# A change to a kernel

A Trainium2 kernel in raw Bass. Each change is traced through the code before it is run; then its result is given, and at the end why.

## The inputs

The reference program's inputs, by name, type and shape:

~~~text
x: float32 [6250, 160]
src: int32 [100000]
dst: int32 [100000]
edge_attr_10: float32 [100000, 10]
edge_attr_12: float32 [100000, 12]
edge_attr_3: float32 [100000, 3]
edge_attr_4: float32 [100000, 4]
edge_attr_64: float32 [100000, 64]
edge_attr_8: float32 [100000, 8]
node_vec1: float32 [6250, 1]
node_vec1_n2: float32 [6250, 1]
node_vec1_n3: float32 [6250, 1]
L0_gnn_W_sc0: float32 [64, 64]
L0_gnn_W_sc1: float32 [32, 32]
L0_gnn_W_l1_0: float32 [64, 64]
L0_gnn_W_l1_1: float32 [32, 32]
L0_gnn_W_fc1: float32 [12, 100]
L0_gnn_W_fc2: float32 [100, 192]
L0_gnn_W_l2_0: float32 [96, 64]
L0_gnn_W_l2_1: float32 [96, 32]
L1_gnn_Ws_sc_a: float32 [64, 64]
L1_gnn_Wv_sc_a: float32 [32, 32]
L1_gnn_Ws_sc_c: float32 [64, 64]
L1_gnn_Wv_sc_c: float32 [32, 32]
L1_gnn_Ws_l1_a: float32 [64, 64]
L1_gnn_Wv_l1_a: float32 [32, 32]
L1_gnn_Ws_l1_c: float32 [64, 64]
L1_gnn_Wv_l1_c: float32 [32, 32]
L1_gnn_W_fc1: float32 [10, 100]
L1_gnn_W_fc2: float32 [100, 192]
L1_gnn_Ws_l2_a: float32 [96, 96]
L1_gnn_Wv_l2_a: float32 [96, 96]
L1_gnn_Ws_l2_c: float32 [96, 96]
L1_gnn_Wv_l2_c: float32 [96, 96]
L1_gnn_Ws_l3: float32 [96, 64]
L1_gnn_Wv_l3: float32 [96, 32]
L2_gnn_W_skip0: float32 [64, 96]
L2_gnn_W_skip1: float32 [32, 32]
L2_gnn_W_nl0: float32 [64, 64]
L2_gnn_W_nl1: float32 [32, 32]
L2_gnn_W_fc1: float32 [64, 64]
L2_gnn_W_fc2: float32 [64, 224]
L2_gnn_W_out_s: float32 [96, 96]
L2_gnn_W_out_v: float32 [128, 32]
L3_gnn_sc_w0: float32 [64, 64]
L3_gnn_sc_w1: float32 [32, 32]
L3_gnn_lin1_w0: float32 [64, 64]
L3_gnn_lin1_w1: float32 [32, 32]
L3_gnn_fc_w1: float32 [8, 64]
L3_gnn_fc_w2: float32 [64, 192]
L3_gnn_lin2_w0: float32 [96, 64]
L3_gnn_lin2_w1: float32 [96, 32]
L3_gnn_lin3_w: float32 [96, 1]
~~~

## The kernel

This version passes the check below. Parts that the changes do not touch are left out, as marked.

~~~python
from contextlib import ExitStack
import numpy as np
import concourse.bass as bass
from concourse import mybir
F32 = mybir.dt.float32
I32 = mybir.dt.int32
BF16 = mybir.dt.bfloat16
U16 = mybir.dt.uint16
ALU = mybir.AluOpType
ACT = mybir.ActivationFunctionType
N = 6250
E = 100000
D = 160
BN = 123
NB = 51
NPAD = BN * NB
LAST = N - (NB - 1) * BN
EC = 782
EPAD = 128 * EC
NOKEY = NPAD - 1
G = 4
GE = 128 * G
NG = 252
ROWS = EPAD + GE
RA, RB = 36, 72
CHA, CHB = 34, 16
NCHA = EC // CHA
SB0, SB1 = 102, 144
SBU = (1, 1, 1, 1)
NT0 = 49
SLOOP = NT0 * sum(SBU)
assert SB0 + 2 * SLOOP + 2 * SB1 == EC and EC % CHA == 0
BLK, LAG = 4, 10
NEV, SKB = 5, 8
ND, KT = 13, 3
NBK = -(-NB // BLK)
def chunks(c0, n):
    return [(c, min(CHB, c0 + n - c)) for c in range(c0, c0 + n, CHB)]
BCH = [chunks(0, SB0), chunks(SB0 + SLOOP, SB1), chunks(SB0 + 2 * SLOOP + SB1, SB1)]
BL0 = [SB0, SB0 + SLOOP + SB1]
MAGIC = 12582912.0
C_S, C_X = float(np.sin(np.pi / 8)), float(np.cos(np.pi / 8))
R3 = float(np.sqrt(3.0))
LAYERS = [
    dict(t="A", kf=12, c0=0, hid=100, wn=192, vb=96, ch=128, nch=3, scale=float(1 / np.sqrt(12.0)), fn=ACT.Silu),
    dict(t="A", kf=10, c0=12, hid=100, wn=192, vb=96, ch=128, nch=3, scale=1.0, fn=ACT.Silu),
    dict(t="B", kf=64, c0=0, hid=64, wn=224, vb=128, ch=120, nch=4, scale=1.0, fn=ACT.Relu),
    dict(t="A", kf=8, c0=22, hid=64, wn=192, vb=96, ch=128, nch=3, scale=float(1 / np.sqrt(8.0)), fn=ACT.Silu),
]
YC, SRCC, LOCC = 30, 34, 35
SHC, DSTC, LOCB, POSC = 64, 69, 70, 71
_INS = [
# ... lines 53 to 61 left out
def program(nc, A, out):
    ctx = ExitStack()
    with ctx:
        def sb(name, shape, dt=F32):
            return ctx.enter_context(nc.sbuf_tensor(name, shape, dt))
        def sem(name):
            return ctx.enter_context(nc.semaphore(name))
        TA = nc.dram_tensor("TA", (ROWS, RA), F32).ap()
        TB = nc.dram_tensor("TB", (ROWS, RB), F32).ap()
        PB = nc.dram_tensor("PB", (EPAD, RB - 64), F32).ap()
        HT = nc.dram_tensor("HT", (NPAD, D), F32).ap()
        SC = nc.dram_tensor("SC", (NPAD, 192), F32).ap()
        X = sb("X", [BN, NB, D])
        ACC = sb("ACC", [128, NB * 4 * BN])
        WK = sb("WK", [128, 11736])
        NP = WK[:, 8704:11736]
        PS = ctx.enter_context(nc.psum_tensor("PS", [128, 4096], F32))
        ident = sb("ident", [128, 128])
        iota1 = sb("iota1", [128, BN])
        ZZ, Z3 = sb("ZZ", [BN, 2, NB]), sb("Z3", [BN, NB])
        Z1, Z2 = ZZ[:, 0, :], ZZ[:, 1, :]
        SA, SCC = sb("SA", [BN, NB]), sb("SCC", [BN, NB])
        STT = sb("STT", [BN, NB, 6])
        MV = sb("MV", [BN, NB, 2])
        VE, RS, NM = sb("VE", [BN, NB]), sb("RS", [BN, NB]), sb("NM", [BN, NB])
        ANG, KK, SN, CS = sb("ANG", [BN, NB]), sb("KK", [BN, NB]), sb("SN", [BN, NB]), sb("CS", [BN, NB])
        TI = [sb("TIA", [64, 256], I32), sb("TIB", [64, 256], I32)]
        BKO = [sb("BKOA", [128, 256]), sb("BKOB", [128, 256])]
        NIF = sb("NIF", [1, 1])
        NI = [sb("NIA", [1, 1], I32), sb("NIB", [1, 1], I32)]
        FLG = sb("FLG", [1, 1], I32)
        WS = [sb("WS0", [64, 128]), sb("WS1", [128, 128]), sb("WS2", [64, 160]), sb("WS3", [64, 128])]
        KV = [sb("KV0", [96, 192]), sb("KV1", [96, 2, 192]), sb("KV2", [96, 192]), sb("KV3", [96, 192])]
        F1 = [sb(f"F1_{l}", [p["kf"], p["hid"]]) for l, p in enumerate(LAYERS)]
        FB = [sb(f"FB{l}", [6 * p["kf"], p["hid"]], BF16) if l != 2 else None for l, p in enumerate(LAYERS)]
        at3 = {0: (24512, 24662), 1: (24762, 24912), 3: (23860, 25012)}
        FP3, FR = {}, {}
        for l, (a3, ar) in at3.items():
            nf, hid = LAYERS[l]["kf"], LAYERS[l]["hid"]
            FP3[l] = [ACC[0:nf, a3 + i * hid // 2:a3 + (i + 1) * hid // 2].bitcast(BF16) for i in range(3)]
            FR[l] = ACC[0:nf, ar:ar + hid]
        identb = sb("identb", [128, 128], BF16)
        F2 = [sb(f"F2_{l}", [p["hid"], p["wn"]]) for l, p in enumerate(LAYERS)]
        OS = [ACC[0:96, 24000 + o:24000 + o + n] for o, n in ((0, 64), (64, 128), (192, 96), (288, 64))]
        OV = [ACC[0:p, 24352 + o:24352 + o + n] for o, n, p in ((0, 32, 96), (32, 64, 96), (96, 32, 128), (128, 32, 96))]
        OS[1], OV[1] = (t.rearrange("p (a n) -> p a n", a=2) for t in (OS[1], OV[1]))
        WO = [sb(f"WO{l}", [p["ch"], p["nch"], (160, 320, 192, 160)[l]]) for l, p in enumerate(LAYERS)]
        L3W = sb("L3W", [96, 1])
        ZERO = sb("ZERO", [128, 1])
        RSC = sb("RSC", [128, 2])
        def wk(a, n, p=128):
            return WK[0:p, a:a + n]
        keyA, keyB = wk(0, EC).bitcast(I32), wk(EC, EC).bitcast(I32)
        nxt = wk(2 * EC, EC).bitcast(I32)
        rec = wk(3 * EC, EC)
# ... lines 117 to 119 left out
        PX = ACC[:, 0:EC * (RB - 64)].rearrange("p (c f) -> p c f", f=RB - 64)
        zero = wk(8 * EC, G * RB)
        masks = ACC[:, 0:NB * 391].bitcast(BF16).rearrange("p (b c) -> p b c", c=EC)
        tb0 = NB * 391
        kf, bq, cum, pos = (ACC[:, tb0 + i * EC:tb0 + (i + 1) * EC] for i in range(4))
        bb = ACC[:, tb0 + 4 * EC:tb0 + 4 * EC + 391].bitcast(BF16)
        z16 = ACC[:, tb0 + 4 * EC + 391:tb0 + 4 * EC + 782].bitcast(BF16)
        LT, ONE = NP[:, 0:128], NP[:, 128:256]
        CNT, INC, OFF = (NP[:, 256 + i * NB:256 + (i + 1) * NB] for i in range(3))
        CF = NP[:, 410:411]
        GI, CMP, BASF = NP[:, 640:896], NP[0:NB, 896:1152], NP[:, 1152:1408]
        GRP, DD, DDB, NGF = NP[0:NB, 411:412], NP[0:NB, 412:413], NP[0:NB, 1408:1536], NP[0:1, 413:414]
        ICC = NP[0:NB, 414:415]
        at = 0
        def take(n, p=128):
            nonlocal at
            v = WK[0:p, at:at + n]
            at += n
            return v
        TT = [take(G * RB) for _ in range(4)]
        GB = [take(G * D).rearrange("p (t f) -> p t f", t=G) for _ in range(2)]
        ET = [take(GE) for _ in range(2)]
        HH = [take(GE) for _ in range(2)]
        OH = [take(G * BN).rearrange("p (t f) -> p t f", t=G) for _ in range(2)]
        MS = [take(G * 480) for _ in range(2)]
# ... lines 145 to 151 left out
        assert at <= 11736, at
        twf = tw.rearrange("p t c f -> p (t c f)")
        XS = [twf[:, i * 144:(i + 1) * 144].bitcast(BF16).rearrange("p (t f) -> p t f", t=G) for i in range(4)]
        XR = twf[:, 576:624].rearrange("p (t f) -> p t f", t=G)
        SL = [tx.rearrange("p t c f -> p (t c f)")[:, u * RB:(u + 2) * RB] for u in range(4)]
# ... lines 157 to 162 left out
        EVL = [EV0, EV1, EV1, EV1]
        SK = [WK[0:BN, 4480 + i * SKB * 192:4480 + (i + 1) * SKB * 192].rearrange("p (j d) -> p j d", j=SKB) for i in range(2)]
        OUTB = WK[0:BN, 0:NB * D].rearrange("p (j d) -> p j d", j=NB)
        SB = 10
        SK3 = [WK[0:BN, NB * D + i * SB * D:NB * D + (i + 1) * SB * D].rearrange("p (j d) -> p j d", j=SB) for i in range(2)]
        OO = [WK[0:BN, 2432 + i * 192:2624 + i * 192] for i in range(2)]
        SG = [WK[0:BN, 2816 + i * 96:2912 + i * 96] for i in range(2)]
        FP = [WK[0:BN, 3008 + i * 160:3168 + i * 160] for i in range(2)]
        hz = [WK[0:BN, 3328 + i * 320:3648 + i * 320] for i in range(2)]
        RW = [NP[0:96, 1856 + i * 96:1952 + i * 96] for i in range(4)]
        RWT = [NP[0:96, 2368 + i * 96:2464 + i * 96] for i in range(4)]
        RW3s, RW3v = NP[0:96, 2880:2944], NP[0:96, 2944:2976]
        def bank(i, n=512, p=128):
            return PS[0:p, i * 512:i * 512 + n]
        psW = [PS[:, i * 1024:(i + 1) * 1024].rearrange("p (t f) -> p t f", t=G) for i in range(2)]
        psH, psT = bank(4), bank(5)
        psTb = bank(5).bitcast(BF16)
        psA = [bank(6), bank(7)]
        psN = [bank(0), bank(1)]
        psO = [bank(i) for i in (2, 3, 0, 1)]
        psC = [bank(4), bank(5)]
        nT, nR = [bank(4), bank(5)], [bank(6), bank(7)]
        s_key, s_x, s_ld, s_w, s_ws, s_sh = (sem(n) for n in ("s_key", "s_x", "s_ld", "s_w", "s_ws", "s_sh"))
        s_g, s_gm = sem("s_g"), sem("s_gm")
        s_d, s_a, s_p = sem("s_d"), sem("s_a"), sem("s_p")
        s_zf = sem("s_zf")
        s_cn, s_cp, s_pos, s_bk = sem("s_cn"), sem("s_cp"), sem("s_pos"), sem("s_bk")
        s_sq, s_sqd, s_shd = sem("s_sq"), sem("s_sqd"), sem("s_shd")
        s_fl, s_gc, s_gi, s_gd, s_gq, s_rk = (sem(n) for n in ("s_fl", "s_gc", "s_gi", "s_gd", "s_gq", "s_rk"))
        s_nx, s_tb, s_free, s_tab = sem("s_nx"), sem("s_tb"), sem("s_free"), sem("s_tab")
# ... lines 193 to 206 left out
        class Edge:
            def __init__(self, l):
                self.L = [sem(f"e{l}_L{i}") for i in range(4)]
                self.G = [sem(f"e{l}_G{i}") for i in range(2)]
                self.T, self.E, self.F1, self.S, self.F2, self.M, self.A, self.V, self.D, self.N = (
                    sem(f"e{l}_{n}") for n in ("T", "E", "F1", "S", "F2", "M", "A", "V", "D", "N"))
        EG = [Edge(l) for l in range(4)]
        block = ctx.enter_context(nc.Block())
        NKEYS = 2
        loads = []
        def kron(l, a, col, W):
            t = KV[l][:, a, :] if l == 1 else KV[l][:, :]
            for c in range(3):
                loads.append((t[32 * c:32 * c + 32, col + 32 * c:col + 32 * c + 32], W))
        w = A
        loads += [(WS[0][:, 0:64], w["L0_gnn_W_l1_0"]), (WS[0][:, 64:128], w["L0_gnn_W_sc0"])]
        kron(0, 0, 0, w["L0_gnn_W_l1_1"])
        kron(0, 0, 96, w["L0_gnn_W_sc1"])
        for a, s in enumerate("ac"):
            loads += [(WS[1][64 * a:64 * a + 64, 0:64], w[f"L1_gnn_Ws_l1_{s}"]),
                      (WS[1][64 * a:64 * a + 64, 64:128], w[f"L1_gnn_Ws_sc_{s}"])]
            kron(1, a, 0, w[f"L1_gnn_Wv_l1_{s}"])
            kron(1, a, 96, w[f"L1_gnn_Wv_sc_{s}"])
            loads += [(RW[a], w[f"L1_gnn_Ws_l2_{s}"]), (RW[2 + a], w[f"L1_gnn_Wv_l2_{s}"])]
        loads += [(RW3s, w["L1_gnn_Ws_l3"]), (RW3v, w["L1_gnn_Wv_l3"])]
        loads += [(WS[2][:, 0:64], w["L2_gnn_W_nl0"]), (WS[2][:, 64:160], w["L2_gnn_W_skip0"])]
        kron(2, 0, 0, w["L2_gnn_W_nl1"])
        kron(2, 0, 96, w["L2_gnn_W_skip1"])
        loads += [(WS[3][:, 0:64], w["L3_gnn_lin1_w0"]), (WS[3][:, 64:128], w["L3_gnn_sc_w0"])]
        kron(3, 0, 0, w["L3_gnn_lin1_w1"])
        kron(3, 0, 96, w["L3_gnn_sc_w1"])
        for l, n in enumerate(("L0_gnn_W_fc", "L1_gnn_W_fc", "L2_gnn_W_fc", "L3_gnn_fc_w")):
            loads += [(F1[l][:, :], w[n + "1"]), (F2[l][:, :], w[n + "2"])]
        loads += [(OS[0], w["L0_gnn_W_l2_0"]), (OV[0], w["L0_gnn_W_l2_1"]),
                  (OS[2], w["L2_gnn_W_out_s"]), (OV[2], w["L2_gnn_W_out_v"]),
                  (OS[3], w["L3_gnn_lin2_w0"]), (OV[3], w["L3_gnn_lin2_w1"]),
                  (L3W[:, :], w["L3_gnn_lin3_w"])]
        places = []
        for l, p in enumerate(LAYERS):
            ns = 96 if l == 2 else 64
            for a in range(2 if l == 1 else 1):
                o_s = OS[l][:, a, :] if l == 1 else OS[l]
                o_v = OV[l][:, a, :] if l == 1 else OV[l]
                blocks = [(0, 96, a * 160, ns, o_s)]
                blocks += [(96 + c * p["vb"], p["vb"], a * 160 + ns + 32 * c, 32, o_v) for c in range(3)]
                for f0, m, col, nn, src in blocks:
                    for k in range(p["nch"]):
                        x0, x1 = max(f0, k * p["ch"]), min(f0 + m, (k + 1) * p["ch"])
                        if x0 < x1:
                            places.append((WO[l][x0 - k * p["ch"]:x1 - k * p["ch"], k, col:col + nn],
                                           src[x0 - f0:x1 - f0, :]))
        def ended(lo, t):
            j = t - 1 if lo == 2 else t
            return j // BLK if 0 <= j < NB and (j % BLK == BLK - 1 or j == NB - 1) else None
        for l in (0, 1, 3):
            nf = LAYERS[l]["kf"]
            for i, k in enumerate((0, 1, 2, 0, 1, 0)):
                places.append((FB[l][nf * i:nf * (i + 1), :], FP3[l][k]))
        def htile(l, j):
            return slice(j * BN, (j + 1) * BN)
        def stored(ln, j):
            k = j % NEV
            return 16 * sum((2 if x >= 2 else 1) * sum(1 for y in range(j if x == ln else NB) if y % NEV == k)
                            for x in range(ln + 1))
        def all_stored(ln):
            return [16 * sum((2 if x >= 2 else 1) * sum(1 for y in range(NB) if y % NEV == k) for x in range(ln + 1))
                    for k in range(NEV)]
        def store(eng, ln, j):
            ev, sm = EVL[ln][j % NEV], s_hd[j % NEV]
            eng.wait_ge(s_ev, ln * NB + j + 1)
            eng.dma_start(HT[htile(ln, j), :], ev[:, 0:160]).then_inc(sm, 16)
            if ln >= 2:
                k = 192 if ln == 2 else 160
                eng.dma_start(SC[htile(ln, j), 0:k], ev[:, 160:160 + k]).then_inc(sm, 16)
        @block.sync
        def _(eng):
# ... lines 283 to 289 left out
            with nc.allow_non_contiguous_dma(reason="small strided weights"):
                for d, s in loads:
                    eng.dma_start(d, s).then_inc(s_w, 16)
                eng.dma_start(sh, A["e3"].rearrange("(p c) f -> p c f", p=128)).then_inc(s_sh, 16)
# ... lines 294 to 309 left out
            def rows_b(t, c, m, sm):
                st = t[:, 0:m * RB].rearrange("p (c f) -> p c f", f=RB)
                eng.dma_start(st[:, :, 0:64], ev[:, c:c + m, :] if isinstance(c, int) else ev[:, bass.ds(c, m), :])\
                   .then_inc(sm, 16)
                eng.dma_start(st[:, :, 64:RB], pv[:, c:c + m, :] if isinstance(c, int) else pv[:, bass.ds(c, m), :])\
                   .then_inc(sm, 16)
# ... lines 316 to 320 left out
            eng.wait_ge(s_wz, 5)
            for d, o in places:
                eng.dma_start(d, o).then_inc(s_wo, 16)
            def put(j):
                eng.wait_ge(s_xo, NB * 3 + j + 1)
                r = BN if j < NB - 1 else LAST
                eng.dma_start(out[j * BN:j * BN + r, :], X[0:r, j, :]).then_inc(s_out, 16)
            for l, p in enumerate(LAYERS):
                e, b = EG[l], 0 if p["t"] == "A" else 1
                R, T = (RA, TA) if b == 0 else (RB, TB)
# ... lines 331 to 338 left out
                def load(i, u):
                    eng.wait_ge(e.M, i * 4 + (u + 1))
                    eng.wait_ge(e.N, i * 4 + (u + 1))
                    r = eng.value_load(TI[b][32:33, bass.ds(i * 4 + (u + 1), 1)], min_val=0, max_val=EPAD)
                    eng.dma_start(TT[u][:, 0:G * R], T[bass.ds(r, GE), :].rearrange("(p t) f -> p (t f)", t=G))\
                       .then_inc(e.L[u], 16)
                if l < 2:
                    def slot(i, u):
                        if not isinstance(i, int) or l:
                            eng.wait_ge(s_bs[u], i * (16 * SBU[u]) + 16 * SBU[u] * NT0 * l)
                            eng.sem_inc(s_sep, 1)
                        rows_b(SL[u], i * sum(SBU) + (BL0[l] + sum(SBU[:u])), SBU[u], s_bl[u])
# ... lines 351 to 375 left out
                    def skip_rows(q):
                        m = min(SKB, NB - q * SKB)
                        eng.dma_start(SK[q % 2][:, 0:m, :],
                                      SC[q * SKB * BN:(q * SKB + m) * BN, 0:192].rearrange("(j p) d -> p j d", p=BN))\
                           .then_inc(s_sk[0][q % 2], 16)
# ... lines 381 to 404 left out
        def _(eng):
# ... lines 406 to 413 left out
            eng.wait_ge(s_g, 8)
            eng.memset(ident[:, :], 0.0).then_inc(s_g, 1)
            eng.memset(LT, 1.0).then_inc(s_g, 1)
            eng.wait_ge(s_g, 10)
# ... lines 418 to 426 left out
            eng.iota(iota1[:, :], [[1, BN]], base=1, channel_multiplier=0,
                     allow_small_or_imprecise_dtypes=True).then_inc(s_g, 1)
            eng.iota(GI[:, :], [[1, 256]], base=-1, channel_multiplier=0,
                     allow_small_or_imprecise_dtypes=True).then_inc(s_gm, 1)
            k = 0
            def fill(st, sl):
                eng.tensor_copy(st[:, :, SRCC:SRCC + 1].bitcast(I32), keyB[:, sl].unsqueeze(2)).then_inc(s_prep, 1)
                eng.tensor_scalar(st[:, :, LOCC:LOCC + 1], keyA[:, sl].unsqueeze(2), 1.0, None, ALU.add).then_inc(s_prep, 1)
            def place(T, ps, st, sm):
                for q in range(st.shape[1]):
                    eng.indirect_dma_start(out=T[:, :], out_offset=bass.IndirectOffsetOnAxis(ap=ps(q), axis=0),
                                           in_=st[:, q, :], in_offset=None).then_inc(sm, 16)
# ... lines 439 to 500 left out
                def follow(i, u):
                    eng.wait_ge(e.A, i * 4 + (u + 2))
                    eng.sem_inc(s_sep, 1)
                def gather(i, u):
                    idx = TT[u][:, 0:G * R].rearrange("p (t f) -> p t f", t=G)
                    eng.wait_ge(e.L[u], i * 16 + 16)
                    eng.wait_ge(e.M, i * 4 + (u + 3))
                    eng.sem_inc(s_sep, 1)
                    for t in range(G):
                        eng.indirect_dma_start(
                            out=GB[u % 2][:, t, :], out_offset=None, in_=HT[:, :],
                            in_offset=bass.IndirectOffsetOnAxis(ap=idx[:, t, vc:vc + 1].bitcast(I32), axis=0))\
                           .then_inc(e.G[u % 2], 16)
                def scatter(i, u):
                    r = SBU[u]
                    st = SL[u][:, 0:r * RB].rearrange("p (c f) -> p c f", f=RB)
                    eng.wait_ge(s_bl[u], i * 32 + (32 * NT0 * l + 32))
                    eng.sem_inc(s_sep, 1)
                    place(TB, lambda q: st[:, q, POSC:POSC + 1].bitcast(I32), st, s_bs[u])
# ... lines 520 to 537 left out
        def _(eng):
# ... lines 539 to 541 left out
            for b in range(NKEYS):
# ... lines 543 to 545 left out
                if b == 0:
                    eng.matmul(psO[1][:, 72:73], ONE, CF, start=True, stop=True)
                eng.matmul(psO[1][0:NB, 64:65], CNT, ONE[:, 0:1], start=True, stop=True).then_inc(s_cp, 1)
                eng.wait_ge(s_gc, b + 1)
                eng.matmul(psC[1][0:NB, 0:1], LT[0:NB, 0:NB], GRP, start=True, stop=True)
                eng.matmul(psC[1][:, 1:2], ONE[0:NB, :], GRP, start=True, stop=True).then_inc(s_gi, 1)
                eng.wait_ge(s_gd, b + 1)
                eng.matmul(psC[0][:, 0:256], ONE[0:NB, :], CMP, start=True, stop=True)
                eng.matmul(psC[0][:, 256:512], DDB, CMP, start=True, stop=True).then_inc(s_gq, 1)
            eng.wait_ge(s_w, 16 * len(loads))
            for i in range(4):
                m = eng.transpose(psN[0][0:96, i * 96:(i + 1) * 96], RW[i], ident[0:96, 0:96])
            m.then_inc(s_rt, 1)
            eng.wait_ge(s_rc, 1)
            for a in range(2):
                eng.matmul(psN[1][0:96, a * 96:a * 96 + 64], RWT[a], RW3s, start=True, stop=True)
                m = eng.matmul(psN[1][0:96, a * 96 + 64:a * 96 + 96], RWT[2 + a], RW3v, start=True, stop=True)
            m.then_inc(s_rt, 1)
            def phase(lo, ln):
                def tnode(j):
# ... lines 566 to 570 left out
                    if base + j >= 2:
                        eng.wait_ge(s_ht, base + j - 1)
                    o, i_ = nT[j % 2], ident[0:BN, 0:BN]
                    if ln == 1:
                        eng.transpose(o[:, 0:BN], hz[j % 2][:, 0:128], i_)
# ... lines 576 to 581 left out
                def mnode(j):
# ... lines 583 to 588 left out
                    if ln == 2:
                        eng.matmul(o[:, 0:64], t[0:64, 0, 0:BN], WS[2][:, 0:64], start=True, stop=True)
                        eng.matmul(o[:, 160:256], t[0:64, 0, 0:BN], WS[2][:, 64:160], start=True, stop=True)
                        eng.matmul(o[:, 64:160], t[0:96, 1, 0:BN], KV[2][:, 0:96], start=True, stop=True)
                        m = eng.matmul(o[:, 256:352], t[0:96, 1, 0:BN], KV[2][:, 96:192], start=True, stop=True)
                    else:
                        v = o[:, 0:320].rearrange("p (a f) -> p a f", a=2)
                        r = 128 if ln == 1 else 64
                        eng.matmul(v[:, :, 0:64], t[0:r, 0, 0:BN], WS[ln][:, :], start=True, stop=True)
                        if ln == 1:
                            for a in range(2):
                                m = eng.matmul(v[:, :, 64:160], t[0:96, 1 + a, 0:BN], KV[1][:, a, :], start=(a == 0), stop=(a == 1))
                        else:
                            m = eng.matmul(v[:, :, 64:160], t[0:96, 1, 0:BN], KV[ln][:, :], start=True, stop=True)
                    m.then_inc(s_po, 1)
                ch, nch = (LAYERS[lo or 0][x] for x in ("ch", "nch"))
                acc = ACC[0:ch, 0:NB * nch * BN].rearrange("p (j k n) -> p j k n", j=NB, k=nch)
                def mout(j):
                    base = lo * NB
                    if j >= 4:
                        if lo == 2:
                            eng.wait_ge(s_o, j - 3)
                        elif lo == 3:
                            eng.wait_ge(s_ox, j - 3)
                        else:
# ... lines 614 to 619 left out
                if lo is not None:
                    eng.wait_ge(s_wo, 16 * len(places))
                if lo == 3:
                    for j in range(NB):
                        m = eng.matmul(nT[0][0:BN, j:j + 1], acc[0:96, j, 0, :], L3W[:, :], start=True, stop=True)
                    m.then_inc(s_pa, 1)
                for t in range(NB + (LAG if ln is not None else 0)):
# ... lines 627 to 638 left out
            for l, p in enumerate(LAYERS):
                kf_, hid, wn, ch, nch = (p[x] for x in ("kf", "hid", "wn", "ch", "nch"))
                nm = ch * nch
                base = l * NB
                e, b = EG[l], 0 if p["t"] == "A" else 1
                R = RA if b == 0 else RB
                eng.wait_ge(s_xn, base + NB)
                eng.wait_ge(s_ev, base + NB)
                eng.wait_ge(s_bk, NKEYS)
                n = eng.value_load(NI[b][0:1, 0:1], min_val=NT0 + 1, max_val=NG // 4 - 1)
                def edge_t(i, u, d):
                    u2, c = (u + d) % 4, (u + d) // 4
                    ef = TT[u2][:, 0:G * R].rearrange("p (t f) -> p t f", t=G)
                    eng.wait_ge(e.L[u2], i * 16 + (16 * c + 16))
                    if not (isinstance(i, int) and i * 4 + u + d == 0):
                        eng.wait_ge(e.E, i * 4 + (u + d))
                    if l != 2:
                        if d == 3:
                            eng.wait_ge(e.D, i * (4 * ND) + (u + 1) * ND)
                        else:
                            eng.wait_ge(s_xp, min(l, 2) + 1)
                    eng.sem_inc(s_sep, 1)
                    for t in range(G):
                        if l != 2:
                            m = eng.transpose(psTb[0:6 * kf_, t * 128:(t + 1) * 128], XS[u2][:, t, 0:6 * kf_], identb[:, :])
                            continue
                        m = eng.transpose(psT[0:kf_, t * 128:(t + 1) * 128], ef[:, t, p["c0"]:p["c0"] + kf_], ident[:, :])
                    m.then_inc(e.T, 1)
                def edge_f1(i, u, d):
                    q = (u + d) % 2
                    eng.wait_ge(e.E, i * 4 + (u + d + 1))
                    if not (isinstance(i, int) and i * 4 + u + d == 0):
                        eng.wait_ge(e.S, i * 4 + (u + d))
                    eng.sem_inc(s_sep, 1)
                    if l != 2:
                        m = eng.matmul(psH[0:hid, :], FB[l][:, :], ET[q].bitcast(BF16)[0:6 * kf_, 0:GE], start=True, stop=True)
                    else:
                        m = eng.matmul(psH[0:hid, :], F1[l][:, :], ET[q][0:kf_, :], start=True, stop=True)
                    m.then_inc(e.F1, 1)
                def edge_f2(i, u, d):
                    q = (u + d) % 2
                    eng.wait_ge(e.S, i * 4 + (u + d + 1))
                    eng.wait_ge(e.M, i * 4 + (u + d + 3))
                    for t in range(G):
                        m = eng.matmul(psW[q][:, t, 0:wn], HH[q][0:hid, t * 128:(t + 1) * 128], F2[l][:, :],
                                       start=True, stop=True)
                    m.then_inc(e.F2, 1)
                def edge_a(i, u):
                    q = u % 2
                    ms = MS[q][:, 0:G * nm].rearrange("p (t f) -> p t f", t=G)
                    eng.wait_ge(e.M, i * 4 + (u + 5))
                    eng.wait_ge(e.N, i * 4 + (u + 5))
                    eng.wait_ge(e.V, i * 4 + (u + 1))
                    for k in range(nch):
                        for t in range(G):
                            m = eng.matmul(psA[q][0:ch, k * BN:(k + 1) * BN], ms[:, t, k * ch:(k + 1) * ch], OH[q][:, t, :],
                                           start=(t == 0), stop=(t == G - 1))
                    m.then_inc(e.A, 1)
                eng.wait_ge(s_wo, 16 * len(places))
                edge_t(0, 0, 0)
                edge_t(0, 0, 1)
# ... lines 700 to 703 left out
                eng.wait_ge(s_az, l + 1)
                eng.matmul(psA[1][0:ch, 0:nch * BN], ACC[0:1, 0:ch], ACC[0:1, 0:nch * BN], start=True, stop=True).then_inc(e.A, 1)
                with eng.Fori(0, n) as i:
                    for u in range(4):
# ... lines 708 to 711 left out
                eng.wait_ge(e.T, n * 4 + 3)
                eng.wait_ge(e.F1, n * 4 + 2)
                eng.wait_ge(e.F2, n * 4 + 1)
                eng.wait_ge(e.E, n * 4 + 2)
                eng.wait_ge(e.S, n * 4 + 2)
# ... lines 717 to 719 left out
        def _(eng):
            own = 0
            eng.wait_ge(s_sq, 1)
            eng.activation(bq, bq, ACT.Sqrt, scale=1.0 / 3.0).then_inc(s_sqd, 1)
            def phase(lo, ln):
                if ln is not None:
                    eng.sem_inc(EG[ln].N, 4)
                def root(k):
                    eng.wait_ge(s_ve, ln * NBK + k + 1)
                    sl = slice(k * BLK, min(NB, (k + 1) * BLK))
                    eng.activation(VE[:, sl], VE[:, sl], ACT.Sqrt).then_inc(s_sd, 1)
                def hid_(j):
                    base = ln * NB
                    eng.wait_ge(s_st, ln * NBK + j // BLK + 1)
                    if ln == 1 and j >= 4:
                        eng.wait_ge(s_hz, j - 3)
                    elif j >= 4:
                        eng.wait_ge(s_tp, base + j - 3)
                    elif ln:
                        eng.wait_ge(s_tp, base)
                        if ln == 2:
                            eng.wait_ge(s_hz, NB)
                    eng.activation(h[j % 4], X[:, j, :], ACT.Relu, bias=NM[:, j:j + 1], scale=RS[:, j:j + 1])\
                       .then_inc(s_h, 1)
                def evac(j):
                    base = ln * NB
                    eng.wait_ge(s_po, base + j + 1)
                    if stored(ln, j):
                        eng.wait_ge(s_hd[j % NEV], stored(ln, j))
                    if base + max(j - NEV + 1, 0):
                        eng.wait_ge(s_xn, base + max(j - NEV + 1, 0))
                    w = 352 if ln == 2 else 320
                    eng.activation(EVL[ln][j % NEV][:, 0:w], nR[j % 2][0:BN, 0:w], ACT.Copy,
                                   scale=Z1[:, j:j + 1] if ln in (0, 3) else 1.0).then_inc(s_ev, 1)
                def gate(j):
                    eng.wait_ge(s_o, j + 1)
                    if j >= 2:
                        eng.wait_ge(s_xo, 2 * NB + j - 1)
                    eng.activation(SG[j % 2], OO[j % 2][:, 0:96], ACT.Sigmoid).then_inc(s_sg, 1)
                def clear(j):
                    if j == 0:
                        eng.wait_ge(s_wz, 5)
                        if lo == 1:
                            a = NB * LAYERS[1]["nch"] * BN
                            eng.activation(ACC[:, a:], ZERO[:, :].to_broadcast([128, NB * BN]), ACT.Copy)
                    eng.wait_ge(s_oo, lo * NB + j + 1)
                    m = LAYERS[lo]["nch"] * BN
                    x = eng.activation(ACC[:, j * m:(j + 1) * m], ZERO[:, :].to_broadcast([128, m]), ACT.Copy)
                    if j == NB - 1:
                        x.then_inc(s_az, 1)
                def spare(j):
                    eng.wait_ge(s_oo, lo * NB + j + 1)
                    eng.activation(OUTB[:, j, :], psO[j % 4][0:BN, 0:160], ACT.Copy).then_inc(s_ox, 1)
                if lo == 3:
                    eng.wait_ge(s_tl, 1)
                for t in range(NB + (LAG + 1 if ln is not None else 0)):
                    n = t - LAG
                    if lo == 3:
                        spare(t)
                        if t == 11:
                            eng.wait_ge(s_an, 1)
                            eng.activation(SN[:, :], SN[:, :], ACT.Sin).then_inc(s_sn, 1)
                            eng.activation(CS[:, :], CS[:, :], ACT.Sin).then_inc(s_sn, 1)
                    if lo == 2 and 1 <= t <= NB:
                        gate(t - 1)
                    if lo in (0, 1) and 2 <= t < NB + 2:
                        clear(t - 2)
                    if ln is not None:
# ... lines 788 to 792 left out
                        if n >= 1:
                            evac(n - 1)
                        if n >= 2 and ln < 3:
                            store(eng, ln, n - 2)
                if ln is not None and ln < 3:
                    store(eng, ln, NB - 1)
            phase(None, 0)
            for l, p in enumerate(LAYERS):
                kf_, hid, vb = p["kf"], p["hid"], p["vb"]
                base = l * NB
                e, b = EG[l], 0 if p["t"] == "A" else 1
                eng.wait_ge(s_bk, NKEYS)
                n = eng.value_load(NI[b][0:1, 0:1], min_val=NT0 + 1, max_val=NG // 4 - 1)
                def edge_e(i, u, d):
                    eng.wait_ge(e.T, i * 4 + (u + d + 1))
                    if not (isinstance(i, int) and i * 4 + u + d < 2):
                        eng.wait_ge(e.F1, i * 4 + (u + d - 1))
                    if l != 2:
                        m = eng.activation(ET[(u + d) % 2].bitcast(BF16)[0:6 * kf_, 0:GE], psTb[0:6 * kf_, 0:GE], ACT.Copy)
                    else:
                        m = eng.activation(ET[(u + d) % 2][0:kf_, :], psT[0:kf_, :], ACT.Copy)
                    m.then_inc(e.E, 1)
                def edge_s(i, u, d):
                    eng.wait_ge(e.F1, i * 4 + (u + d + 1))
                    if not (isinstance(i, int) and i * 4 + u + d < 2):
                        eng.wait_ge(e.F2, i * 4 + (u + d - 1))
                    eng.activation(HH[(u + d) % 2][0:hid, :], psH[0:hid, :], p["fn"], scale=p["scale"]).then_inc(e.S, 1)
                edge_e(0, 0, 0)
                edge_e(0, 0, 1)
                edge_s(0, 0, 0)
                edge_s(0, 0, 1)
                def edge_n(i, u):
                    q = u % 2
                    R, y1 = (RB, SHC) if l == 2 else (RA, YC + 1)
                    tb = TT[u][:, 0:G * R].rearrange("p (t f) -> p t f", t=G)
                    m4 = MS[q][:, 0:G * (96 + 3 * vb)].rearrange("p (t f) -> p t f", t=G)
                    eng.wait_ge(e.D, i * (4 * ND) + (u * ND + KT))
                    for t in range(G):
                        for c in range(3):
                            m = eng.activation(m4[:, t, 96 + vb * c:160 + vb * c], tt_[q][:, t, :], ACT.Copy,
                                               scale=tb[:, t, y1 + c:y1 + c + 1])
                    m.then_inc(e.N, 1)
                with eng.Fori(0, n) as i:
# ... lines 836 to 842 left out
        def _(eng):
            own = 0
            def v(ins):
                nonlocal own
                own += 1
                ins.then_inc(s_d, 1)
                return own
            def w_(k=None):
                eng.wait_ge(s_d, own if k is None else k)
# ... lines 852 to 854 left out
            def rank(ps, b, sm):
                k = 0
                v_ = 0
                for q in range(NB):
                    t = (cum, kf)[q % 2]
                    eng.tensor_tensor_scan(t, masks[:, q, :], z16, OFF[:, q:q + 1], ALU.add, ALU.add).then_inc(sm, 1)
                    v_ += 1
                    eng.wait_ge(sm, v_)
                    eng.copy_predicated(pos, masks[:, q, :].bitcast(U16), t).then_inc(sm, 1)
                    v_ += 1
                eng.wait_ge(sm, v_)
                eng.tensor_copy(ps, pos).then_inc(s_pos, 1)
            for b, key in enumerate((keyA, keyB)):
                v(eng.tensor_scalar(kf, key, 1.0, None, ALU.add))
                w_()
                if b == 0:
                    v(eng.scalar_tensor_tensor(out=cum, in0=nxt, scalar=1.0, in1=kf, op0=ALU.add, op1=ALU.is_lt,
                                               accum_out=CF))
                v(eng.tensor_scalar(bq, kf, float(-(BN + 1) // 2), 1.0 / BN, ALU.add, ALU.mult))
                w_()
                v(eng.tensor_scalar(bq, bq, MAGIC, -MAGIC, ALU.add, ALU.add))
# ... lines 876 to 938 left out
            w_()
            eng.tensor_tensor(bq, kf, rec, ALU.add).then_inc(s_sq, 1)
            eng.wait_ge(s_sqd, 1)
            v(eng.reciprocal(rec, bq))
# ... lines 943 to 948 left out
            eng.sem_inc(s_tb, 1)
            eng.wait_ge(s_w, 16 * len(loads))
            eng.wait_ge(s_g, 12)
            r32 = float(1 / np.sqrt(32.0))
            r96 = float(1 / np.sqrt(96.0))
            def mul(t, c):
                v(eng.tensor_scalar(t, t, float(c), None, ALU.mult))
# ... lines 956 to 995 left out
            def phase(lo, ln):
# ... lines 997 to 1000 left out
                def stats(k):
                    js = range(k * BLK, min(NB, (k + 1) * BLK))
                    sl = slice(js[0], js[-1] + 1)
                    if lo is not None:
                        eng.wait_ge(s_xo, lo * NB + js[-1] + 1)
                    for j in js:
                        v(eng.bn_stats(STT[:, j, :], X[:, j, :]))
                    w_()
                    for j in js:
                        v(eng.bn_aggr(MV[:, j, :], STT[:, j, :]))
                    w_()
                    eng.tensor_scalar(VE[:, sl], MV[:, sl, 1], 1e-5, None, ALU.add).then_inc(s_ve, 1)
                def norm(k):
                    sl = slice(k * BLK, min(NB, (k + 1) * BLK))
                    eng.wait_ge(s_sd, ln * NBK + k + 1)
                    v(eng.reciprocal(RS[:, sl], VE[:, sl]))
                    w_()
                    eng.scalar_tensor_tensor(out=NM[:, sl], in0=MV[:, sl, 0], scalar=-1.0, in1=RS[:, sl],
                                             op0=ALU.mult, op1=ALU.mult).then_inc(s_st, 1)
                def hscale(j):
                    eng.wait_ge(s_h, NB + j + 1)
                    if j >= 2:
                        eng.wait_ge(s_tp, NB + j - 1)
                    for c0, m in ((0, 64), (64, 96)):
                        o = hz[j % 2][:, 2 * c0:2 * c0 + 2 * m].rearrange("p (a f) -> p a f", a=2)
                        x = eng.tensor_tensor(o, h[j % 4][:, c0:c0 + m].unsqueeze(1).to_broadcast([BN, 2, m]),
                                              ZZ[:, :, j:j + 1].to_broadcast([BN, 2, m]), ALU.mult)
                    x.then_inc(s_hz, 1)
                def hcopy(j):
                    base = ln * NB
                    eng.wait_ge(s_tp, base + j + 1)
                    if base + j >= 2:
                        eng.wait_ge(s_po, base + j - 1)
                    t, o = hT[j % 2], nT[j % 2].rearrange("p (a n) -> p a n", a=4)
                    r, a = (128, 3) if ln == 1 else (64, 2)
                    eng.tensor_copy(t[0:r, 0, 0:BN], o[0:r, 0, 0:BN])
                    eng.tensor_copy(t[0:96, 1:a, 0:BN], o[0:96, 1:a, 0:BN]).then_inc(s_ht, 1)
                def xnode(j):
                    eng.wait_ge(s_ev, ln * NB + j + 1)
                    if ln < 2:
                        eng.tensor_tensor(X[:, j, :], X[:, j, :], EVL[ln][j % NEV][:, 160:320], ALU.add).then_inc(s_xn, 1)
                    else:
                        eng.sem_inc(s_xn, 1)
# ... lines 1044 to 1068 left out
                def fin2(j):
                    eng.wait_ge(s_sg, j + 1)
                    o, s, f = OO[j % 2], SG[j % 2], FP[j % 2]
                    v(eng.tensor_tensor(f[:, 0:64], o[:, 0:64], s[:, 0:64], ALU.mult))
                    v(eng.tensor_tensor(f[:, 64:160].rearrange("p (c w) -> p c w", c=3),
                                        o[:, 96:192].rearrange("p (c w) -> p c w", c=3),
                                        s[:, 64:96].unsqueeze(1).to_broadcast([BN, 3, 32]), ALU.mult))
                    w_()
                    eng.tensor_tensor(X[:, j, :], X[:, j, :], f, ALU.add).then_inc(s_xo, 1)
                def xout(j):
# ... lines 1079 to 1082 left out
                    if lo == 0:
                        eng.scalar_tensor_tensor(out=X[:, j, :], in0=o[:, 0:160], scalar=Z1[:, j:j + 1], in1=X[:, j, :],
                                                 op0=ALU.mult, op1=ALU.add).then_inc(s_xo, 1)
                    elif lo == 1:
                        v(eng.scalar_tensor_tensor(out=X[:, j, :], in0=o[:, 0:160], scalar=SA[:, j:j + 1], in1=X[:, j, :],
                                                   op0=ALU.mult, op1=ALU.add))
                        w_()
                        eng.scalar_tensor_tensor(out=X[:, j, :], in0=o[:, 160:320], scalar=SCC[:, j:j + 1], in1=X[:, j, :],
                                                 op0=ALU.mult, op1=ALU.add).then_inc(s_xo, 1)
                    elif lo == 2:
                        eng.wait_ge(s_sk[0][j // SKB % 2], 16 * (j // SKB // 2 + 1))
                        if j >= 2:
# ... lines 1095 to 1105 left out
                for t in range(NB + (LAG + 1 if ln is not None else 0)):
                    n = t - LAG
                    if lo is not None and t < NB:
                        xout(t)
                    if lo == 2 and 1 <= t <= NB:
                        fin2(t - 1)
                    if ln is not None:
                        if ln == 1 and 0 <= n + 2 < NB:
                            hscale(n + 2)
                        if 0 <= n + 1 < NB:
# ... lines 1116 to 1122 left out
                        if k is not None:
                            norm(k)
                if lo == 2 and ln is None:
                    fin2(NB - 1)
                if lo is not None:
                    eng.wait_ge(s_xo, (lo + 1) * NB)
            phase(None, 0)
            for l, p in enumerate(LAYERS):
# ... lines 1131 to 1134 left out
                R = RA if b == 0 else RB
# ... lines 1136 to 1141 left out
                def parts(u):
                    c0, kf = p["c0"], p["kf"]
                    ef = TT[u][:, 0:G * RA].rearrange("p (t f) -> p t f", t=G)[:, :, c0:c0 + kf]
                    x, xr = XS[u], XR[:, :, 0:kf]
                    hh = x[:, :, 0:3 * kf].rearrange("p t (a f) -> p t a f", a=3)
                    mm = x[:, :, 3 * kf:5 * kf].rearrange("p t (a f) -> p t a f", a=2)
                    return (lambda: eng.tensor_copy(hh, ef.unsqueeze(2).to_broadcast([128, G, 3, kf])),
                            lambda: eng.tensor_tensor(xr, ef, x[:, :, 0:kf], ALU.subtract),
                            (lambda: eng.tensor_copy(mm, xr.unsqueeze(2).to_broadcast([128, G, 2, kf])),
                             lambda: eng.tensor_tensor(x[:, :, 5 * kf:6 * kf], xr, x[:, :, 3 * kf:4 * kf], ALU.subtract)))
                if l != 2:
                    eng.wait_ge(s_xn, NB * (l + 1))
                    for x in range(NEV):
                        eng.wait_ge(s_hd[x], all_stored(l)[x])
                    for u in range(3):
                        eng.wait_ge(e.L[u], 16)
                        x0, x1, x2 = parts(u)
                        for x in (x0, x1) + x2:
                            v(x())
                            w_()
                    eng.sem_inc(s_xp, 1)
                def bucket(i, u):
                    return eng.value_load(TI[b][0:1, bass.ds(i * 4 + u, 1)], min_val=0, max_val=NB - 1)
                def add(i, u, q, j):
                    eng.wait_ge(e.A, i * 4 + (u + 4))
                    eng.tensor_tensor(acc[:, bass.ds(j, 1), :], acc[:, bass.ds(j, 1), :],
                                      psA[q][0:ch, 0:na].unsqueeze(1), ALU.add).then_inc(e.V, 1)
                with eng.Fori(0, n) as i:
                    for u in range(4):
# ... lines 1171 to 1176 left out
                        W = psW[q]
                        done = 0
                        def op(ins):
                            nonlocal done
                            ins.then_inc(e.D, 1)
                            done += 1
                            return done
                        def need(k):
                            eng.wait_ge(e.D, i * (4 * ND) + (u * ND + k))
# ... lines 1186 to 1194 left out
                        if l != 2:
# ... lines 1196 to 1199 left out
                            kp = op(eng.tensor_tensor(tp[q], e1, y1b.to_broadcast([128, G, 3, 32]), ALU.mult))
                            eng.wait_ge(e.F2, i * 4 + (u + 1))
                            eng.wait_ge(e.N, i * 4 + (u + 4))
                            kt = op(eng.tensor_tensor(tt_[q], W[:, :, 64:128], e0, ALU.mult))
# ... lines 1204 to 1226 left out
                        else:
                            need(1)
                            kp = op(eng.tensor_tensor(tp[q], e1, y1b.to_broadcast([128, G, 3, 32]), ALU.mult))
                            eng.wait_ge(e.F2, i * 4 + (u + 1))
                            eng.wait_ge(e.N, i * 4 + (u + 4))
                            kt = op(eng.tensor_tensor(tt_[q], W[:, :, 64:128], e0, ALU.mult))
# ... lines 1233 to 1262 left out
                eng.wait_ge(e.V, n * 4 + 1)
                eng.wait_ge(e.F1, n * 4 + 2)
                eng.wait_ge(e.F2, n * 4 + 1)
                eng.wait_ge(e.T, n * 4 + 3)
                if l < 2:
# ... lines 1268 to 1273 left out
def kernel(**inputs):
# ... lines 1275 to 1279 left out
    def rows(t, n):
        return _np.concatenate([t, _np.zeros((n - t.shape[0],) + t.shape[1:], t.dtype)])
    def key(t):
        return _np.concatenate([t, _np.full((EPAD - E,), NOKEY, t.dtype)])
# ... lines 1284 to 1297 left out
    for name in _INS:
        t = host[name]
        arrays[f"in_{name}"] = t
        args[name] = nc.dram_tensor(f"in_{name}", t.shape, _mybir.dt.from_np(t.dtype), kind="ExternalInput").ap()
    o = nc.dram_tensor("out_0", (N, D), _mybir.dt.float32, kind="ExternalOutput").ap()
# ... lines 1303 to 1308 left out
~~~

## The check

Each version is built for the chip and then run in the instruction-level simulator with its race detector on. The run must end, and the outputs must be finite and agree with the reference within bounds. A version can fail by a data race, a semaphore race, a deadlock, NaN or inf, wrong values, a read of memory that it has not written, or a refusal by the build. The simulator fills memory that was never written with NaN and refuses most reads of bytes that still belong to an earlier tile.

## Change 1, to the kernel above

~~~diff
--- before.py
+++ after.py
@@ -92,8 +92,9 @@
         FLG = sb("FLG", [1, 1], I32)
         WS = [sb("WS0", [64, 128]), sb("WS1", [128, 128]), sb("WS2", [64, 160]), sb("WS3", [64, 128])]
         KV = [sb("KV0", [96, 192]), sb("KV1", [96, 2, 192]), sb("KV2", [96, 192]), sb("KV3", [96, 192])]
-        F1 = [sb(f"F1_{l}", [p["kf"], p["hid"]]) for l, p in enumerate(LAYERS)]
-        FB = [sb(f"FB{l}", [6 * p["kf"], p["hid"]], BF16) if l != 2 else None for l, p in enumerate(LAYERS)]
+        F1 = [sb(f"F1_{l}", [128 if l == 2 else p["kf"], p["hid"]]) for l, p in enumerate(LAYERS)]
+        FB = [sb(f"FB{l}", [112 if l == 3 else 6 * p["kf"], p["hid"]], BF16) if l != 2 else None
+              for l, p in enumerate(LAYERS)]
         at3 = {0: (24512, 24662), 1: (24762, 24912), 3: (23860, 25012)}
         FP3, FR = {}, {}
         for l, (a3, ar) in at3.items():
@@ -101,7 +102,7 @@
             FP3[l] = [ACC[0:nf, a3 + i * hid // 2:a3 + (i + 1) * hid // 2].bitcast(BF16) for i in range(3)]
             FR[l] = ACC[0:nf, ar:ar + hid]
         identb = sb("identb", [128, 128], BF16)
-        F2 = [sb(f"F2_{l}", [p["hid"], p["wn"]]) for l, p in enumerate(LAYERS)]
+        F2 = [sb(f"F2_{l}", [128 if l >= 2 else p["hid"], p["wn"]]) for l, p in enumerate(LAYERS)]
         OS = [ACC[0:96, 24000 + o:24000 + o + n] for o, n in ((0, 64), (64, 128), (192, 96), (288, 64))]
         OV = [ACC[0:p, 24352 + o:24352 + o + n] for o, n, p in ((0, 32, 96), (32, 64, 96), (96, 32, 128), (128, 32, 96))]
         OS[1], OV[1] = (t.rearrange("p (a n) -> p a n", a=2) for t in (OS[1], OV[1]))
@@ -177,6 +178,7 @@
         psW = [PS[:, i * 1024:(i + 1) * 1024].rearrange("p (t f) -> p t f", t=G) for i in range(2)]
         psH, psT = bank(4), bank(5)
         psTb = bank(5).bitcast(BF16)
+        psHH = [bank(4)[:, 0:256], bank(5)[:, 256:512]]
         psA = [bank(6), bank(7)]
         psN = [bank(0), bank(1)]
         psO = [bank(i) for i in (2, 3, 0, 1)]
@@ -236,7 +238,12 @@
         kron(3, 0, 0, w["L3_gnn_lin1_w1"])
         kron(3, 0, 96, w["L3_gnn_sc_w1"])
         for l, n in enumerate(("L0_gnn_W_fc", "L1_gnn_W_fc", "L2_gnn_W_fc", "L3_gnn_fc_w")):
-            loads += [(F1[l][:, :], w[n + "1"]), (F2[l][:, :], w[n + "2"])]
+            k, h_ = LAYERS[l]["kf"], LAYERS[l]["hid"]
+            loads += [(F1[l][0:k, :], w[n + "1"]), (F2[l][0:h_, :], w[n + "2"])]
+            if l == 2:
+                loads += [(F1[l][64:128, :], w[n + "1"])]
+            if l >= 2:
+                loads += [(F2[l][64:128, :], w[n + "2"])]
         loads += [(OS[0], w["L0_gnn_W_l2_0"]), (OV[0], w["L0_gnn_W_l2_1"]),
                   (OS[2], w["L2_gnn_W_out_s"]), (OV[2], w["L2_gnn_W_out_v"]),
                   (OS[3], w["L3_gnn_lin2_w0"]), (OV[3], w["L3_gnn_lin2_w1"]),
@@ -262,6 +269,8 @@
             nf = LAYERS[l]["kf"]
             for i, k in enumerate((0, 1, 2, 0, 1, 0)):
                 places.append((FB[l][nf * i:nf * (i + 1), :], FP3[l][k]))
+                if l == 3:
+                    places.append((FB[l][64 + nf * i:64 + nf * (i + 1), :], FP3[l][k]))
         def htile(l, j):
             return slice(j * BN, (j + 1) * BN)
         def stored(ln, j):
@@ -652,17 +661,26 @@
                     eng.wait_ge(e.L[u2], i * 16 + (16 * c + 16))
                     if not (isinstance(i, int) and i * 4 + u + d == 0):
                         eng.wait_ge(e.E, i * 4 + (u + d))
+                    if l >= 2 and d == 3:
+                        eng.wait_ge(e.S, i * 4 + (u + 3))
                     if l != 2:
                         if d == 3:
                             eng.wait_ge(e.D, i * (4 * ND) + (u + 1) * ND)
                         else:
                             eng.wait_ge(s_xp, min(l, 2) + 1)
                     eng.sem_inc(s_sep, 1)
-                    for t in range(G):
-                        if l != 2:
+                    if l < 2:
+                        for t in range(G):
                             m = eng.transpose(psTb[0:6 * kf_, t * 128:(t + 1) * 128], XS[u2][:, t, 0:6 * kf_], identb[:, :])
-                            continue
-                        m = eng.transpose(psT[0:kf_, t * 128:(t + 1) * 128], ef[:, t, p["c0"]:p["c0"] + kf_], ident[:, :])
+                    else:
+                        for t in range(2):
+                            for a in (0, 64):
+                                if l == 2:
+                                    m = eng.matmul(psT[a:a + 64, t * 128:(t + 1) * 128], ef[:, a // 32 + t, 0:64],
+                                                   ident[:, :], start=True, stop=True)
+                                else:
+                                    m = eng.transpose(psTb[a:a + 64, t * 128:(t + 1) * 128],
+                                                      XS[u2][:, a // 32 + t, 0:64], identb[:, :])
                     m.then_inc(e.T, 1)
                 def edge_f1(i, u, d):
                     q = (u + d) % 2
@@ -670,18 +688,30 @@
                     if not (isinstance(i, int) and i * 4 + u + d == 0):
                         eng.wait_ge(e.S, i * 4 + (u + d))
                     eng.sem_inc(s_sep, 1)
-                    if l != 2:
+                    if l < 2:
                         m = eng.matmul(psH[0:hid, :], FB[l][:, :], ET[q].bitcast(BF16)[0:6 * kf_, 0:GE], start=True, stop=True)
                     else:
-                        m = eng.matmul(psH[0:hid, :], F1[l][:, :], ET[q][0:kf_, :], start=True, stop=True)
+                        for a in (0, 64):
+                            if l == 2:
+                                m = eng.matmul(psHH[a // 64][a:a + 64, :], F1[l][a:a + 64, :], ET[q][a:a + 64, 0:256],
+                                               start=True, stop=True)
+                            else:
+                                m = eng.matmul(psHH[a // 64][a:a + 64, :], FB[l][a:a + 48, :],
+                                               ET[q].bitcast(BF16)[a:a + 48, 0:256], start=True, stop=True)
                     m.then_inc(e.F1, 1)
                 def edge_f2(i, u, d):
                     q = (u + d) % 2
                     eng.wait_ge(e.S, i * 4 + (u + d + 1))
                     eng.wait_ge(e.M, i * 4 + (u + d + 3))
-                    for t in range(G):
-                        m = eng.matmul(psW[q][:, t, 0:wn], HH[q][0:hid, t * 128:(t + 1) * 128], F2[l][:, :],
-                                       start=True, stop=True)
+                    if l < 2:
+                        for t in range(G):
+                            m = eng.matmul(psW[q][:, t, 0:wn], HH[q][0:hid, t * 128:(t + 1) * 128], F2[l][:, :],
+                                           start=True, stop=True)
+                    else:
+                        for t in range(2):
+                            for a in (0, 64):
+                                m = eng.matmul(psW[q][:, a // 32 + t, 0:wn], HH[q][a:a + 64, t * 128:(t + 1) * 128],
+                                               F2[l][a:a + 64, :], start=True, stop=True)
                     m.then_inc(e.F2, 1)
                 def edge_a(i, u):
                     q = u % 2
@@ -807,16 +837,24 @@
                     eng.wait_ge(e.T, i * 4 + (u + d + 1))
                     if not (isinstance(i, int) and i * 4 + u + d < 2):
                         eng.wait_ge(e.F1, i * 4 + (u + d - 1))
-                    if l != 2:
+                    if l < 2:
                         m = eng.activation(ET[(u + d) % 2].bitcast(BF16)[0:6 * kf_, 0:GE], psTb[0:6 * kf_, 0:GE], ACT.Copy)
+                    elif l == 2:
+                        m = eng.activation(ET[(u + d) % 2][:, 0:256], psT[:, 0:256], ACT.Copy)
                     else:
-                        m = eng.activation(ET[(u + d) % 2][0:kf_, :], psT[0:kf_, :], ACT.Copy)
+                        m = eng.activation(ET[(u + d) % 2].bitcast(BF16)[:, 0:256], psTb[:, 0:256], ACT.Copy)
                     m.then_inc(e.E, 1)
                 def edge_s(i, u, d):
                     eng.wait_ge(e.F1, i * 4 + (u + d + 1))
                     if not (isinstance(i, int) and i * 4 + u + d < 2):
                         eng.wait_ge(e.F2, i * 4 + (u + d - 1))
-                    eng.activation(HH[(u + d) % 2][0:hid, :], psH[0:hid, :], p["fn"], scale=p["scale"]).then_inc(e.S, 1)
+                    hh = HH[(u + d) % 2]
+                    if l < 2:
+                        m = eng.activation(hh[0:hid, :], psH[0:hid, :], p["fn"], scale=p["scale"])
+                    else:
+                        for a in (0, 64):
+                            m = eng.activation(hh[a:a + 64, 0:256], psHH[a // 64][a:a + 64, :], p["fn"], scale=p["scale"])
+                    m.then_inc(e.S, 1)
                 edge_e(0, 0, 0)
                 edge_e(0, 0, 1)
                 edge_s(0, 0, 0)
@@ -1153,6 +1191,9 @@
                     eng.wait_ge(s_xn, NB * (l + 1))
                     for x in range(NEV):
                         eng.wait_ge(s_hd[x], all_stored(l)[x])
+                    if l == 3:
+                        v(eng.memset(twf[:, 0:576], 0.0))
+                        w_()
                     for u in range(3):
                         eng.wait_ge(e.L[u], 16)
                         x0, x1, x2 = parts(u)
~~~

### Trace

1. The hunks, in order.
 - F1[2] grows to 128 rows, FB[3] to 112, F2[2] and F2[3] to 128. Free sizes stay.
 - psHH is added: bank 4 columns 0:256, and bank 5 columns 256:512.
 - `loads` and `places` gain second copies at partition 64.
 - edge_t waits on e.S for l >= 2, d == 3, and packs the G=4 blocks into two halves of psT/psTb.
 - edge_f1 and edge_f2 split by row halves a in (0, 64).
 - edge_e and edge_s read the packed layout.
 - A DVE memset of `twf[:, 0:576]` is added for l == 3.

2. Space and weights. The language reserves a tile's bytes on all 128 partitions, so more rows at the same width cost nothing. Does every row that is read get written? F1[2] is 0:64 plus 64:128. F2[2] and F2[3] have hid 64, so 0:64 plus 64:128. FB[3] gets 8i to 8i+8 for i = 0..5, rows 0:48, and again 64:112. Rows 48:64 stay unwritten, but edge_f1 reads `FB[l][a:a + 48, :]`, which skips them. The waits `16 * len(loads)` and `16 * len(places)` grow with the lists. Scaling of the weights lies partly in omitted lines; whether it names whole tiles is not visible.

3. Packing order. For l >= 2, block `a // 32 + t` goes to partitions a:a+64, columns t*128. So blocks 0, 1 lie in the low half and 2, 3 in the high half. edge_f1 keeps the columns, edge_s writes `hh[a:a + 64, 0:256]`, and edge_f2 sends half a, column block t, to `psW[q][:, a // 32 + t, 0:wn]`. The four indices 0, 2, 1, 3 are each written once, with the right edges.

4. Legality of the transposes. For l == 2, lhsT is ef [128, 64] and rhs is ident [128, 128]; the output is [64, 128] fp32, equal to ef.T. For l == 3, XS has 144 fp32 words = 288 bf16, or 72 per t, so 0:64 is in bounds. psTb's output is bf16 with unit step and even runs, which the Trainium skill's PSUM page says lands at each element's own address. Do columns 48:64 hold NaN? `eng.memset(twf[:, 0:576], 0.0)` covers all four XS views, followed by `w_()`; the later writes reach only 6*8 = 48 columns. Even so edge_f1 contracts only 48 rows.

5. Could the memset hit live bytes? It follows the waits on s_xn and on every s_hd at all_stored(l), on the DVE queue. XS[0..2] was already written there in the old code; XS[3] and the spare columns are new. The declaration of tw is omitted, but evacuation, the X update and the HT stores have all ended, and the earlier DVE work has been passed through their waits. The first loop writes to XS come later on DVE. No printed reader of twf remains.

6. Row tiles into one bank. In edge_f2, a=0 writes indices 0, 1 (the first bank of psW[q]); a=64 writes indices 2, 3 (the second). Two row tiles never share a bank. In edge_f1, a=0 writes bank 4 and a=64 bank 5. This closes the row-tile hazard of the PSUM page. No group accumulates, so start=True clearing a neighbour's bits changes no data.

7. Bank 5 now carries psT (all partitions, columns 0:256) and psHH[1] (partitions 64:128, columns 256:512). Different columns of one bank × quadrant still collide, so PE against ACT must be ordered. Middle trip, u = 1, i = 0. T(4) waits e.E >= 4, so E(3) has read psT, and e.S >= 4, so S(3) has read psHH[1]. F1(3) waits e.E >= 4, thus E(3) is over, and S >= 3. ACT's next read of psT is E(4), which needs T >= 5. If F1(3) precedes T(4) on PE, no overlap exists.

8. Is that PE order certain? The loop body is omitted. T(u+3) needs S(u+2), which needs F1(u+2); if T came first in the body, the loop would stop. For l == 3 T also waits `(u + 1) * ND` of e.D, the complete DVE work of tile u, which fits a place late in the trip. The new wait is satisfiable only with F1 first, and the printed text does not contradict it.

9. First trips. The tail counts T n*4+3, F1 n*4+2, F2 n*4+1 imply a prologue of T0, T1, T2, F1(0), F1(1), F2(0). Printed are T0 and T1; four calls are omitted. Does F1(0) collide with E(1)? F1(0) waits only e.E >= 1, so if it directly followed T1, its bank 5 half could run beside ACT's read of psT for tile 1. If T2 follows T1, its `eng.wait_ge(e.E, i * 4 + (u + d))` is e.E >= 2, E(1) is done, and F1(0) on the same queue is behind that wait. ACT then runs S(0), S(1) before E(2). F1(1) waits S >= 1. That order is clean.

10. T2 has d == 2 and no S wait. Placed after F1(0) it could overlap S(0)'s or S(1)'s read of bank 5. Thus the clean prologue is exactly T0, T1, T2, then F1. The order lies in omitted lines and stays an open risk, not a finding.

11. Reuse and tail. E(u+2) waits F1 >= u+1, so ET's old reader is done; S(u+2) waits F2 >= u+1 for HH. The last trip, u = 3, i = n-1: S >= 4n+2 is reached by S's own 2+4n count. The tail waits e.S and e.E at n*4+2 and the last T, so the node phase starts on quiet banks 4 and 5. edge_n(u) depends on F2(u) of an earlier trip, so the new wait makes no cycle through ACT.

12. Weighing. Nothing printed is certain to fail. Arithmetic, weights, row tiles and steady waits close. The riskiest new access is F1's high half in bank 5 beside E and T; the steady loop closes it with `eng.wait_ge(e.S, i * 4 + (u + 3))` and F1's wait on e.E. A prologue with F1(0) before T2 would make it a PSUM bank conflict, which is the main alternative. The forecast is a pass with moderate confidence.

Verdict before the run: it passes the check (chance of passing: 58 in 100).

### Result

The version passed the check. It also gave the right result on a Trainium2 chip.

## Why change 1 passed

A near version produced NaN or inf:

~~~text
NonfiniteError: PS has 5 nan elements, 0.017438616071428572%
~~~

From that version to this one:

~~~diff
--- before.py
+++ after.py
@@ -680,6 +680,6 @@
                                                    ident[:, :], start=True, stop=True)
                                 else:
-                                    m = eng.transpose(psTb[a:a + 48, t * 128:(t + 1) * 128],
-                                                      XS[u2][:, a // 32 + t, 0:48], identb[:, :])
+                                    m = eng.transpose(psTb[a:a + 64, t * 128:(t + 1) * 128],
+                                                      XS[u2][:, a // 32 + t, 0:64], identb[:, :])
                     m.then_inc(e.T, 1)
                 def edge_f1(i, u, d):
@@ -843,5 +843,5 @@
                         m = eng.activation(ET[(u + d) % 2][:, 0:256], psT[:, 0:256], ACT.Copy)
                     else:
-                        m = eng.activation(ET[(u + d) % 2].bitcast(BF16)[0:112, 0:256], psTb[0:112, 0:256], ACT.Copy)
+                        m = eng.activation(ET[(u + d) % 2].bitcast(BF16)[:, 0:256], psTb[:, 0:256], ACT.Copy)
                     m.then_inc(e.E, 1)
                 def edge_s(i, u, d):
@@ -1192,4 +1192,7 @@
                     for x in range(NEV):
                         eng.wait_ge(s_hd[x], all_stored(l)[x])
+                    if l == 3:
+                        v(eng.memset(twf[:, 0:576], 0.0))
+                        w_()
                     for u in range(3):
                         eng.wait_ge(e.L[u], 16)
~~~

The near version broke at layer 3's packed transpose and the activation that reads it. Two halves sit at partitions 0 and 64, and each carries 6*8 = 48 useful rows. `edge_e` copies them with one activation, so it also reads the rows in the gap.

In the near version the transposes wrote `psTb[a:a + 48, ...]`, while the activation read `psTb[0:112, 0:256]`. Partitions 48 to 63 were read without being written by that transpose. The message fits this view: 112 * 256 = 28672 elements, and 5 of 28672 is 0.0174386%. Likely those 5 were left-over fp32 words seen as bf16. The gap is 16 * 256 = 4096 elements.

The passing version transposes `XS[u2][:, a // 32 + t, 0:64]` into `psTb[a:a + 64, ...]`, so all 128 partitions are fresh when `psTb[:, 0:256]` is read. The source columns 48:64 are zero because `eng.memset(twf[:, 0:576], 0.0)` covers all four XS views (4 * 144 = 576) before `s_xp` is raised.

The rule comes from the check and the message: NaN is caught where an activation reads it. `edge_f1` takes only `a:a + 48`, so the gap rows never enter the product. No run of the wider transposes without the memset is shown.

The trace in hindsight. Step 4 decided the point: it asked about columns 48:64 and closed them with the memset. It missed half of the risk, since it never named the activation that reads partitions 48:64 of each half; its "Even so edge_f1 contracts only 48 rows" is true, but the near run failed at a read of PS.

Steps 8, 9 and 10 rested on left-out lines. The pass fits F1 ahead of T in the loop body, as step 8 argued from the waits, and the detector found no race in the prologue that step 10 left open; the order itself is still not printed. Step 12 ranked bank 5's sharing as the riskiest access, ahead of the gap rows.

To carry over. When blocks are packed at padded partition offsets and evacuated by one wide instruction, check that every partition it reads, gaps included, was freshly written from initialised source columns, even where the later matmul skips the gap.
